# A change to a kernel

A Trainium2 kernel in raw Bass for eight cores. Each change is traced through the code before it is run; then its result is given, and at the end why.

## The inputs

From the reference program:

~~~python
kernel_name = 'mk_recurrent_d2_jaxref_r8_0ba7a1'
~~~

The reference program's inputs, by name, type and shape, before any split over the cores:

~~~text
L0_attn_x: float32 [4, 256, 512]
L0_attn_wq: float32 [512, 512]
L0_attn_wk: float32 [512, 512]
L0_attn_wv: float32 [512, 512]
L0_attn_wo: float32 [512, 512]
L0_ffn_gate_w: float32 [8, 512]
L0_ffn_gate_b: float32 [8]
L0_ffn_expert_w: float32 [8, 512, 512]
L0_ffn_expert_b: float32 [8, 512]
L1_attn_w_qkv: float32 [768, 512]
L1_attn_b_qkv: float32 [768]
L1_attn_w_dense: float32 [512, 512]
L1_attn_b_dense: float32 [512]
L1_ffn_router_w: float32 [4, 512]
L1_ffn_A: float32 [4, 16, 512]
L1_ffn_B: float32 [4, 512, 16]
~~~

## The kernel

This version passes the check below. Parts that the changes do not touch are left out, as marked.

~~~python
from collections import namedtuple
from contextlib import ExitStack
import numpy as np
import concourse.bass as bass
from concourse import mybir
from concourse.alu_op_type import AluOpType as ALU
F32 = mybir.dt.float32
F16 = mybir.dt.float16
BF16 = mybir.dt.bfloat16
U32 = mybir.dt.uint32
ACT = mybir.ActivationFunctionType
AX = mybir.AxisListType
CORES = 8
BATCH, SEQ, C = 4, 256, 512
P = 128
TILES = SEQ // P
CH = C // P
QT = (TILES, 1)
HEADS, HD = 32, 16
KV_HEADS = 8
GROUP = 4
PAIRS = GROUP // 2
GROUPS = HEADS // GROUP
# ... lines 24 to 29 left out
RANK, LORA = 16, 4
# ... lines 31 to 39 left out
LATE = W_QKV0 // 512
# ... lines 41 to 44 left out
SLOTS = 6
# ... lines 46 to 50 left out
def build(nc, a):
    ctx = ExitStack()
    with ctx:
        def sb(name, shape, dt=F32):
            return ctx.enter_context(nc.sbuf_tensor(name, shape, dt))
        def ps(name, shape, dt=F32):
# ... lines 57 to 64 left out
        bias = sb("bias", [P, 2, 512], F16)
# ... lines 66 to 101 left out
        qT1 = w_all[:, LATE + 1].rearrange("p a c (j n) -> p (a c) j n", j=PAIRS)[:, :, :, 0:P]
        qmT = sb("qmT", [P, PAIRS, SEQ], F16)
        p32 = sb("p32", [P, 4 * 512])
        rot, cosx = p32, p32[:, W_QKV1:2 * W_QKV1]
# ... lines 106 to 118 left out
        chosen = sb("chosen", [P, TILES, EXPERTS], F16)
        below = sb("below", [P, TILES, EXPERTS], F16)
# ... lines 121 to 123 left out
        first = sb("first", [P, 1], mybir.dt.int32)
# ... lines 125 to 127 left out
        chosenT = sb("chosenT", [EXPERTS, SEQ], F16)
# ... lines 129 to 134 left out
        mid = sb("mid", [P, LORA * RANK])
        mid16 = sb("mid16", [P, 2, LORA * RANK], F16)
        midT = sb("midT", [P, P], F16)
# ... lines 138 to 142 left out
        tT = psT[:, :].bitcast(F16)
        o_ps = psO[:, 0:TILES * GROUP * (HD + 1)].rearrange("p (t h v) -> p t h v", t=TILES, h=GROUP)
        both = """x_in xn bn mv var rstd xt_ps xt_hi xt_lo proj small rope v_hi v_lo qk_hi qk_lo cleared logits top top_at top_f
            attn at_ps at_hi at_lo out th gated weighed"""
        one = """const x_32 x_out w_hi w_lo ones made masks rot cosx swap flags
            mid_raw chosen chosen_T chosenT permT ranks place slot_of early first perm upper nat_hi nat_lo gather xs_hi xs_lo twice apart mine ffn_in expert mixed y_hi y_lo y_ps resid
            t1 q_t k_t s_ps s_max t2 qm_t st p32 p_hi p_lo p_lo_rest pv recip ident k_low
            r_bias r_exp r_first r_sel r_eg r_sum r_rec r_gate mid mid_hi mid_lo mid_ps midT delta v_ps final
            queries1 keys1 q_in k_in k_first k_rest p32_first off_diag q_again0 k_again0 qk_again1"""
        names = one.split() + [n + l for n in both.split() for l in "01"] + [f"staged{i}" for i in range(SLOTS + EXTRA)]
        s = {n: ctx.enter_context(nc.semaphore("s_" + n)) for n in names}
        block = ctx.enter_context(nc.Block())
        pieces, until = [], {}
        def block_of(e):
            return (e + LATE) % EXPERTS
        def weight(name, dst, src, at, width):
# ... lines 159 to 161 left out
            until[name] = len(pieces)
        def small_weight(name, dst, src):
            pieces.append((dst, src))
            until[name] = len(pieces)
        for part in range(3):
            weight(f"qkv0_{part}", w_all[:, part], a["w_qkv0"][part], 0, 512)
            if part == 0:
                small_weight("small", w_small[:], a["w_small"])
        for e in range(EXPERTS):
            weight(f"exp{e}", w_all[:, block_of(e)], a["w_exp"][e], 0, 512)
        weight("o0", w_o0, a["w_o0"], 0, C)
        small_weight("bias", bias[:], a["bias"])
        weight("kv1", w_qkv1, a["w_kv1"], 512, 256)
        weight("q1", w_qkv1, a["w_q1"], 0, 512)
        small_weight("b", w_b[:], a["w_b"])
        weight("o1", w_o1, a["w_o1"], 0, C)
        N = len(pieces)
# ... lines 179 to 183 left out
        def slot_at(n):
            if n < SLOTS:
                return slots[:, n, :]
            half, n = (late[0], n - SLOTS) if n < SLOTS + 2 else (late[1], n - SLOTS - 2)
            return half[:, SLOT * n:SLOT * (n + 1)]
# ... lines 189 to 200 left out
        E0 = until["exp0"] - 1
        HI_FIRST, HI_LAST = [E0 + k for k in (0, 1, 4, 6, 9, 11, 14, 16)], [E0 + k for k in (0, 3, 5, 8, 10, 13, 15, 17)]
        LO_FIRST, LO_LAST = [E0 - 1] + [E0 + k for k in (1, 3, 5, 8, 10, 13, 15)], HI_FIRST
        class Pieces:
            count = WHOLE
            def until(self, up_to):
                lo, self.count = self.count, max(self.count, up_to)
                return range(lo, self.count)
        def heads(x, lo, hi):
            return x[:, lo:hi].rearrange("p (h d) -> p h d", d=HD)
        def stacks(l, t, part):
            if part == 1:
                return ks0[:, t] if l == 0 else ks1[:, t]
            return qs[0][:, t] if l == 0 else qs[1][:, 0, part // 2 * HEADS // 2:(part // 2 + 1) * HEADS // 2]
        def stacked(l, part, lo, hi):
            src = heads(rot, lo, hi)
# ... lines 217 to 223 stand in the diff
            return t + 1 if l == 0 else TILES - t
        def maxima_before(n):
            return 3 * min(n, GROUPS) + 2 * max(n - GROUPS, 0)
        def score_banks(l):
            return 3 if l == 0 else 2
        start_pe = [("turn", 0, 0), ("keep_warm", 2), ("queries0", 0, 0), ("turn", 0, 1), ("queries0", 0, 1), ("queries0", 1, 0), ("small", 0), ("queries0", 1, 1),
                    ("proj", 0, 0, 1), ("proj", 0, 1, 1), ("proj", 0, 0, 2)]
        start_act = [("turn", 0, 0), ("turn", 0, 1), ("weights", 4), ("natural",), ("proj", 0, 0, 0), ("weights", 5), ("stack", 0, 0, 0), ("proj", 0, 1, 0), ("weights", 7),
                     ("stack", 0, 1, 0), ("proj", 0, 0, 1), ("stack", 0, 0, 1), ("proj", 0, 1, 1), ("again", 0, 1), ("stack", 0, 1, 1), ("again", 1, 1), ("proj", 0, 0, 2), ("weights", 8)]
# ... lines 233 to 248 stand in the diff
        def on_pe(x):
            return x[0] not in OFF_PE
        def out0_bank(t):
            return (2, 1)[t]
        def y_bank(t):
            return (4, 3)[t]
        OUT0_FIRST = (STEPS // 2, STEPS // 2)
        START_BANK = {("queries0", 0, 0): 2, ("queries0", 0, 1): 2, ("queries0", 1, 0): 4, ("queries0", 1, 1): 4, ("turn", 0, 0): 0, ("turn", 0, 1): 1, ("proj", 0, 0, 0): 2, ("proj", 0, 1, 0): 4, ("small", 0): 3, ("proj", 0, 0, 1): 5, ("proj", 0, 1, 1): 6,
                      ("proj", 0, 0, 2): 1, ("keep_warm", 2): 6}
        BETWEEN_BANK = {("turn", 1, 1): 5, ("keep_warm", 4): 0, ("proj", 1, 1, 0): 6, ("turn", 1, 0): 0, ("proj", 1, 1, 1): 1, ("proj", 1, 0, 1): 2, ("queries", 0): 5,
                        ("proj", 1, 1, 2): 6, ("keys", 0): 0, ("small", 1): 5, ("out0", 0): 2, ("out0", 1): 1, ("out0_rest", 0): 2, ("out0_rest", 1): 1,
                        ("y", 0): 4, ("y", 1): 3, ("gate", 0): 4, ("gate", 1): 3}
        def program(job, start, run0, between, run1):
            for x in start:
                job(START_BANK.get(x, 0), *x)
            run0(turns(0))
            for x in between:
                job(BETWEEN_BANK.get(x, 0), *x)
# ... lines 267 to 272 left out
        K_AT = PAIRS * SEQ
        MID_AT = K_AT + 2 * P
        def turned_queries(l):
            w = P * QT[l]
            return tT[:, 0:PAIRS * w].rearrange("p (j n) -> p j n", j=PAIRS)
        def turned_chunk(l):
            return psW[:, 0:P * TILES] if l == 0 else psT[:, K_AT // 2:K_AT // 2 + P * QT[l]]
        def queries(x, pair):
            return qT[x.group % 2][:, pair, :] if x.layer == 0 else qT1[:, x.group, pair, :]
        def keys(x, pair):
# ... lines 283 to 312 left out
        def _(sp):
            for t in range(TILES):
                sp.dma_start(x0[:, t, :], a["x"][:, t, :]).then_inc(s[f"x_in{t}"], 16)
            for i in range(N):
# ... lines 317 to 328 left out
        def _(pool):
# ... lines 330 to 344 left out
            def clear(l):
# ... lines 346 to 355 left out
            clear(0)
# ... lines 357 to 360 left out
                               pattern=[[1, P]], channel_multiplier=-1).then_inc(s["upper"], 1)
            def rms(l, t):
                pool.wait_ge(s[f"var{l}"], done(l, t))
                pool.tensor_tensor(rstd[:, t:t + 1], var_eps[:, t:t + 1], minus_half[:, t:t + 1], ALU.pow).then_inc(s[f"rstd{l}"], 1)
            def job(_, kind, *at):
                if kind == "var":
# ... lines 367 to 372 stand in the diff
                        m = number0(t, part)
                        lo, hi = 512 * m, 512 * (m + 1)
                    else:
                        m, lo, hi = PROJ1[t, part]
                    pool.wait_ge(s[f"qk_hi{l}"], m + 1)
                    dst, src, low = stacks(l, t, part), stacked(l, part, lo, hi), (2 if part == 1 else 1) * HD
                    pool.tensor_tensor(dst[..., low:low + HD], src, dst[..., 0:HD], ALU.subtract).then_inc(s[f"qk_lo{l}"], 1)
# ... lines 380 to 402 left out
            program(job, start_pool, run0, between_pool, run1)
        @block.scalar
        def _(act):
            so_far = Pieces()
            def split(up_to):
                for i in so_far.until(up_to):
                    act.wait_ge(*staged(i))
                    if i == until[f"exp{EXPERTS - 1}"]:
                        act.wait_ge(s["w_lo"], halves(SLOTS + EXTRA))
                    if i == until[f"exp{EXPERTS - LATE - 1}"]:
                        act.wait_ge(s["v_ps"], TILES)
                    dst, src = piece(i)
                    act.activation(dst[:, 0], src, ACT.Copy, scale=WS).then_inc(s["w_hi"], 1)
            def job(bank, kind, *at):
                ps = bank_of[bank]
                half = ps.bitcast(F16)
                if kind in ("weights", "high"):
                    split(*at)
                elif kind == "turn":
                    l, t = at
                    act.wait_ge(s[f"xt_ps{l}"], done(l, t))
# ... lines 424 to 428 left out
                elif kind == "proj":
                    l, t, part = at
                    if l == 0 and part < 2:
# ... lines 432 to 435 left out
                        dst2 = rot[:, 512 * m:512 * (m + 1)].rearrange("p (n two) -> p n two", two=2)
                        act.activation(dst2[:, :, 0], src2[:, :, 1], ACT.Copy, scale=rope0[:, t, 1:2])
                        act.activation(dst2[:, :, 1], src2[:, :, 0], ACT.Copy, scale=rope0[:, t, 2:3]).then_inc(s["rot"], 1)
# ... lines 439 to 441 left out
                    elif part == 1:
                        act.wait_ge(s["cosx"], PROJ1[t, part][0] + 1)
                        act.activation(vs[1][:, t, :, 0:HD], heads(ps, 128, 256), ACT.Copy, scale=OUT).then_inc(s["v_hi1"], 1)
                elif kind == "stack":
                    l, t, part = at
                    if l == 0:
                        m = number0(t, part)
                        lo, hi = 512 * m, 512 * (m + 1)
                    else:
                        m, lo, hi = PROJ1[t, part]
                    dst = stacks(l, t, part)
                    act.wait_ge(s[f"rope{l}"], m + 1)
                    act.activation(dst[..., 0:HD], stacked(l, part, lo, hi), ACT.Copy).then_inc(s[f"qk_hi{l}"], 1)
                    if l == 1:
                        j = 1 if part == 1 else 2
                        act.activation(dst[..., j * HD:(j + 1) * HD], stacked(l, part, lo, hi), ACT.Copy).then_inc(s["qk_again1"], 1)
# ... lines 458 to 474 left out
                    act.activation(y_split[:, 0, t, :], ffn[:, t, :], ACT.Copy, scale=OUT).then_inc(s["y_hi"], 1)
                elif kind == "choose" and at[0] == 1:
                    act.wait_ge(s["r_bias"], 1)
                    act.activation(r_exp[:], logits[1][:, 0, 0:LORA], ACT.Exp, bias=r_bias[:, 0:1]).then_inc(s["r_exp"], 1)
                elif kind == "gate":
# ... lines 480 to 488 stand in the diff
                    act.wait_ge(s["keys1"], at[0] + 1)
                    act.wait_ge(s["off_diag"], 1)
                    src = half.rearrange("p (h n) -> p h n", n=SEQ)[BLK:P]
                    if at[0] == 0:
                        act.activation(kT1[BLK:P, 0:2, 1, :], src[:, 0:2], ACT.Copy).then_inc(s["k_first"], 1)
                        act.activation(kT1[BLK:P, 2:4, 1, :], src[:, 2:4], ACT.Copy).then_inc(s["k_in"], 1)
                    else:
                        act.activation(kT1[BLK:P, first:first + KV_HEADS // 2, 1, :], src, ACT.Copy).then_inc(s["k_rest"], 1)
                elif kind == "mid":
                    act.wait_ge(s["mid_ps"], 1)
                    act.activation(midT[:], half[:, MID_AT:MID_AT + P], ACT.Copy).then_inc(s["midT"], 1)
                elif kind == "delta":
                    act.wait_ge(s["delta"], 1)
# ... lines 502 to 508 left out
            def turned_keys_of(x):
                if x.n > 1:
                    act.wait_ge(s["st"], x.n - 1)
                dst, src = kT[x.group % 2], tT[:, K_AT:K_AT + PAIRS * SEQ].rearrange("p (j n) -> p j n", j=PAIRS)
# ... lines 513 to 536 left out
            def chunk_hi(x):
                l, c = x.layer, x.group // 2
                act.wait_ge(s[f"at_ps{l}"], c + 1)
                act.activation(aT[l][:, 0, c, :], turned_chunk(l), ACT.Copy, scale=XS).then_inc(s[f"at_hi{l}"], 1)
            def run0(these):
                turned(these[0])
                job(4, "proj", 0, 1, 2)
                turned(these[1])
                for k in range(GROUPS):
# ... lines 546 to 548 left out
                    split(HI_FIRST[k])
# ... lines 550 to 557 left out
                    if k:
                        split(HI_LAST[k])
                split(until["bias"])
                job(0, "split_y", 0)
                split(until["q1"] - 1)
                job(0, "split_y", 1)
# ... lines 564 to 571 stand in the diff
                    if k < GROUPS:
                        with_maxima(these[k])
                    if k:
# ... lines 575 to 581 stand in the diff
            act.activation(r_bias[:], minus_half[:, 0:1], ACT.Exp)
            program(job, start_act, run0, between_act, run1)
        @block.vector
        def _(dve):
            def wait_alone(name, value):
                dve.wait_ge(s["const"], 16)
                dve.wait_ge(s[name], value)
            so_far = Pieces()
            def split(up_to):
                for i in so_far.until(up_to):
                    dst, src = piece(i)
                    dve.wait_ge(s["w_hi"], halves(i + 1))
                    dve.scalar_tensor_tensor(out=dst[:, 1], in0=src, scalar=WS, in1=dst[:, 0],
                                             op0=ALU.mult, op1=ALU.subtract).then_inc(s["w_lo"], 1)
            def norm_stats(l, t):
                dve.bn_stats(stats[:, t, :], x0[:, t, :]).then_inc(s[f"bn{l}"], 1)
            def norm_var(l, lo, hi, count):
                dve.wait_ge(s[f"bn{l}"], count)
                for t in range(lo, hi):
                    dve.bn_aggr(mv[:, t, :], stats[:, t, :]).then_inc(s[f"mv{l}"], 1)
                dve.wait_ge(s[f"mv{l}"], count)
                dve.tensor_scalar(var_eps[:, lo:hi], mv[:, lo:hi, 1], EPS, None, ALU.add).then_inc(s[f"var{l}"], 1)
            def norm_x(l, t):
                dve.wait_ge(s[f"rstd{l}"], done(l, t))
# ... lines 606 to 616 left out
            def gate_logits(ps):
                dve.wait_ge(s["small0"], 1)
                for t in range(TILES):
                    dve.scalar_tensor_tensor(out=logits[0][:, t, :], in0=ps[:, EXPERTS * t:EXPERTS * (t + 1)], scalar=OUT,
                                             in1=gate_bias, op0=ALU.mult, op1=ALU.add).then_inc(s["logits0"], 1)
            def choose():
# ... lines 623 to 628 left out
            def slots_of(ps):
# ... lines 630 to 634 left out
                dve.tensor_reduce(slot_of[:], place[:], AX.X, ALU.add).then_inc(s["slot_of"], 1)
                dve.wait_ge(s["early"], 1)
                with nc.allow_low_precision(reason="a whole number up to 8"):
                    dve.tensor_reduce(first[:], early[:], AX.X, ALU.add).then_inc(s["first"], 1)
# ... lines 639 to 642 left out
            def shares(ps):
# ... lines 644 to 647 left out
                dve.tensor_reduce(mine[:, EXPERTS:UNITS], twice[:], AX.X, ALU.add)
                dve.wait_ge(s["apart"], 1)
                dve.tensor_tensor(mine[:, 0:EXPERTS], ps[:, 0:EXPERTS], apart[:], ALU.add).then_inc(s["mine"], 1)
            def router_logits(ps):
                dve.wait_ge(s["small1"], 1)
                dve.tensor_scalar(logits[1][:, 0, 0:LORA], ps[:, 0:LORA], OUT, None, ALU.mult).then_inc(s["logits1"], 1)
                dve.tensor_copy(mid[:], ps[:, LORA:LORA + LORA * RANK]).then_inc(s["mid_raw"], 1)
            def route():
# ... lines 656 to 660 left out
                dve.scalar_tensor_tensor(out=r_sel[:], in0=iota8[:, 0:LORA], scalar=top_f[1][:, 0, 1:2], in1=r_sel[:],
                                         op0=ALU.is_equal, op1=ALU.add).then_inc(s["r_sel"], 1)
            def gates():
# ... lines 664 to 667 left out
                dve.tensor_reduce(r_sum[:], r_exp[:], AX.X, ALU.add).then_inc(s["r_sum"], 1)
# ... lines 669 to 675 left out
                each = mid[:].rearrange("p (e r) -> p e r", e=LORA)
                dve.tensor_tensor(each, each, r_gate[:].unsqueeze(2).broadcast_to([P, LORA, RANK]), ALU.mult).then_inc(s["mid"], 1)
                dve.wait_ge(s["mid"], 1)
                dve.tensor_copy(mid16[:, 0, :], mid[:]).then_inc(s["mid_hi"], 1)
                dve.wait_ge(s["mid_hi"], 1)
                dve.tensor_tensor(mid16[:, 1, :], mid[:], mid16[:, 0, :], ALU.subtract).then_inc(s["mid_lo"], 1)
# ... lines 682 to 691 left out
            def late_values(l, t, ps, lo, hi):
                dve.wait_ge(s[f"v_hi{l}"], done(l, t))
                dve.scalar_tensor_tensor(out=vs[l][:, t, :, HD + 1:VW], in0=heads(ps, lo, hi), scalar=OUT,
                                         in1=vs[l][:, t, :, 0:HD], op0=ALU.mult, op1=ALU.subtract).then_inc(s[f"v_lo{l}"], 1)
            def job(bank, kind, *at):
                ps = bank_of[bank]
                if kind == "weights":
                    split(*at)
                elif kind == "flags":
                    flags()
                elif kind == "var":
                    t, = at
                    norm_var(1, t, t + 1, done(1, t))
                elif kind == "norm1":
                    norm_x(1, *at)
                elif kind == "turn":
                    l, t = at
                    tok = slice(t * P, (t + 1) * P)
                    dve.wait_ge(s[f"xt_hi{l}"], done(l, t))
                    dve.scalar_tensor_tensor(out=xT[:, 1, :, tok], in0=ps.rearrange("p (c n) -> p c n", c=CH), scalar=XS,
                                             in1=xT[:, 0, :, tok], op0=ALU.mult, op1=ALU.subtract).then_inc(s[f"xt_lo{l}"], 1)
# ... lines 713 to 718 left out
                elif kind == "chosen":
                    shares(ps[:, SEL_AT:SEL_AT + TILES * EXPERTS])
                    half = ps.bitcast(F16)
                    dve.wait_ge(s["chosen_T"], 1)
                    dve.tensor_scalar(permT[:], half[:, 0:TILES * SEQ].rearrange("p (t n) -> p t n", t=TILES), XS * WS, None, ALU.mult).then_inc(s["permT"], 1)
                    dve.tensor_scalar(chosenT[:], half[0:EXPERTS, TILES * SEQ:(TILES + 1) * SEQ], XS, None, ALU.mult).then_inc(s["chosenT"], 1)
# ... lines 725 to 729 left out
                elif kind == "small":
                    (gate_logits, router_logits)[at[0]](ps)
                elif kind == "choose":
                    (choose, route)[at[0]]()
# ... lines 734 to 744 left out
                elif kind == "gates":
                    gates()
                elif kind == "proj":
                    l, t, part = at
                    if l == 0 and part < 2:
                        m = number0(t, part)
                        dst = rot[:, 512 * m:512 * (m + 1)]
                        dve.wait_ge(s["rot"], number0(t, part) + 1)
                        dve.scalar_tensor_tensor(out=dst, in0=ps, scalar=rope0[:, t, 0:1], in1=dst,
                                                 op0=ALU.mult, op1=ALU.add).then_inc(s["rope0"], 1)
                    if l == 1:
                        n_h, half = KV_HEADS if part == 1 else HEADS // 2, HD // 2
                        w = HD * n_h
                        m, at_lo, at_hi = PROJ1[t, part]
                        dst = heads(rot, at_lo, at_hi)
                        dve.wait_ge(s["proj1"], m + 1)
                        for lo in (0, half):
                            hi = half - lo
                            last_ = dve.tensor_tensor(dst[:, :, lo:lo + half], heads(ps, 0, w)[:, :, hi:hi + half],
                                                      sin1[:, t, lo:lo + half].unsqueeze(1).broadcast_to([P, n_h, half]), ALU.mult)
# ... lines 765 to 774 stand in the diff
                    t, = at
                    late_values(1, t, bank_of[BETWEEN_BANK["proj", 1, t, 1]], 128, 256)
                elif kind == "expert":
                    u, = at
                    dve.wait_ge(s["expert"], u + 1)
                    if u:
# ... lines 781 to 785 left out
                    dve.scalar_tensor_tensor(out=dst, in0=ps, scalar=mine[:, u:u + 1], in1=dst,
                                             op0=ALU.mult, op1=ALU.add).then_inc(s["mixed"], 1)
                elif kind == "gate":
                    t, = at
                    dve.wait_ge(s["th0"], done(1, t))
                    dve.scalar_tensor_tensor(out=ffn[:, t, :], in0=th[:, t, :], scalar=1.0, in1=ps,
                                             op0=ALU.add, op1=ALU.mult).then_inc(s["gated0"], 1)
                elif kind == "weigh":
                    t, = at
                    ps = bank_of[out0_bank(t)]
                    dve.wait_ge(s["gated0"], done(1, t))
                    dve.wait_ge(s["out0"], done(1, t))
                    dve.scalar_tensor_tensor(out=ffn[:, t, :], in0=ps, scalar=0.5 * OUT * OUT, in1=ffn[:, t, :],
                                             op0=ALU.mult, op1=ALU.mult).then_inc(s["weighed0"], 1)
                elif kind == "resid":
                    t, = at
                    dve.wait_ge(s["weighed0"], done(1, t))
# ... lines 803 to 812 stand in the diff
                    dve.wait_ge(s["keys1"], at[0] + 1)
                    dve.wait_ge(s["off_diag"], 1)
                    if at[0] == 0:
                        dve.tensor_copy(kT1[0:BLK, 0:2, 0, :], half[0:BLK, 0:2]).then_inc(s["k_first"], 1)
                        dve.tensor_copy(kT1[0:BLK, 2:4, 0, :], half[0:BLK, 2:4]).then_inc(s["k_in"], 1)
                    else:
                        dve.tensor_copy(kT1[0:BLK, first:first + KV_HEADS // 2, 0, :], half[0:BLK]).then_inc(s["k_rest"], 1)
                elif kind == "delta":
                    dve.wait_ge(s["th1"], 1)
                    dve.scalar_tensor_tensor(out=th[:, 1, :], in0=th[:, 1, :], scalar=1.0, in1=ps,
                                             op0=ALU.add, op1=ALU.mult).then_inc(s["gated1"], 1)
# ... lines 824 to 828 left out
                elif kind == "add":
                    dve.wait_ge(s["weighed1"], 1)
                    dve.tensor_tensor(result, result, x0[:, 1, :], ALU.add).then_inc(s["final"], 1)
            def k_turned(x):
# ... lines 833 to 835 left out
                dst, src = kT[x.group % 2], tT[:, K_AT:K_AT + PAIRS * SEQ].rearrange("p (j n) -> p j n", j=PAIRS)
                dve.tensor_copy(dst[0:BLK, :, 0, :], src[0:BLK]).then_inc(s["k_t"], 1)
            def maxima(x, lo=0, hi=3):
                at, first, q = maxima_before(x.n), GROUP * x.group, qs[x.layer]
                for j in range(lo, min(hi, score_banks(x.layer))):
                    dve.wait_ge(s["s_ps"], at + j + 1)
                    if x.layer == 0 and j == 0:
                        out, src = q[:, 0, first:first + GROUP, MAXROW], psS[:, at % 2, :].rearrange("p (h k) -> p h k", h=GROUP)
                    else:
                        pair = j - (x.layer == 0)
                        out = q[:, QT[x.layer] - 1, first + PAIRS * pair:first + PAIRS * (pair + 1), MAXROW]
                        src = psS[:, (at + j) % 2, :].rearrange("p (h k) -> p h k", h=PAIRS)
# ... lines 848 to 862 left out
            def low_rest(x):
                lo, hi = low_share(x), 512 * score_banks(x.layer)
                dve.wait_ge(s["p32"], x.n + 1)
                dve.wait_ge(s["pv"], last_low(x))
                dve.tensor_tensor(low_place(x)[:, lo:hi], exact_place(x)[:, lo:hi], high_place(x)[:, lo:hi],
                                  ALU.subtract).then_inc(s["p_lo_rest"], 1)
            def chunk_lo(x):
                l, c = x.layer, x.group // 2
                dve.wait_ge(s[f"at_hi{l}"], c + 1)
                dve.scalar_tensor_tensor(out=aT[l][:, 1, c, :], in0=turned_chunk(l), scalar=XS, in1=aT[l][:, 0, c, :],
                                         op0=ALU.mult, op1=ALU.subtract).then_inc(s[f"at_lo{l}"], 1)
# ... lines 874 to 876 left out
            def run0(these):
# ... lines 878 to 882 left out
                job(4, "proj", 0, 1, 2)
                job(0, "natural")
                for k in range(GROUPS):
# ... lines 886 to 889 left out
                    split(LO_FIRST[k])
# ... lines 891 to 898 left out
                    if k == 1:
                        job(6, "chosen")
                        dve.wait_ge(s["first"], 1)
                        loaded.append(dve.value_load(first[0:1, 0:1], min_val=1, max_val=EXPERTS))
                    split(LO_LAST[k])
                    if k:
                        job(0, "expert", k - 1)
# ... lines 906 to 921 stand in the diff
                    if k + 1 < GROUPS:
                        maxima(these[k + 1])
                    else:
                        low_rest(these[GROUPS - 2])
                    if k > 2 and chunked(these[k - 3]):
# ... lines 927 to 929 left out
                    for x in beside_dve.get(k, []):
# ... lines 931 to 935 left out
                job(1, "delta")
# ... lines 937 to 955 left out
            program(job, start_dve, run0, between_dve, run1)
        @block.tensor
        def _(pe):
            def keep_warm(out, n):
# ... lines 960 to 962 left out
            keep_warm(psO[:], 12)
            pe.wait_ge(s["made"], 1)
            pe.wait_ge(s["masks"], 5)
            def product(out, lhs, t, w, lo, start=True, part=(0, STEPS)):
                at = slice(t * P, (t + 1) * P)
                steps = [(c, i, j) for c in range(CH) for i, j in ((0, 0), (0, 1), (1, 0))]
                for c, i, j in steps[slice(*part)]:
                    last_ = pe.matmul(out, lhs[:, i, c, at], w[:, j, c, lo:lo + out.shape[1]], start=start and (c, i, j) == steps[0],
# ... lines 971 to 987 left out
            def add_row(out, row, at=0):
                for j in range(2):
                    pe.matmul(out, ones[row:row + 1, :], bias[row:row + 1, j, at:at + out.shape[1]], start=j == 0, stop=False)
            def turn_q(x):
                q, g, w = qs[x.layer], x.group, QT[x.layer]
                for j in range(PAIRS):
# ... lines 994 to 998 left out
            def turn_qk(x):
# ... lines 1000 to 1009 left out
                for t in range(TILES):
                    for j in range(PAIRS):
# ... lines 1012 to 1014 left out
            def scores(x, lo=0, hi=3):
# ... lines 1016 to 1020 left out
                elif k == 0:
                    pe.wait_ge(s["q_in"], 1)
# ... lines 1023 to 1025 left out
                elif k == GROUPS // 2:
                    pe.wait_ge(s["q_in"], 2)
# ... lines 1028 to 1048 left out
            def scores_t(x):
# ... lines 1050 to 1056 left out
                if l == 0:
                    for j in range(PAIRS):
# ... lines 1059 to 1061 left out
                        for h in range(2):
                            pe.matmul(out[:, h, :], keys(x, j)[:, h, 0:P], qmT[:, j, :], start=False, stop=True, skip_group_check=True)
                else:
                    for j in range(PAIRS):
                        for h in range(2):
                            pe.matmul(place[:, 0, P * (2 * j + h):P * (2 * j + h + 1)], keys(x, j)[:, h, 0:P], qmT[:, j, 0:P],
# ... lines 1068 to 1072 left out
                for j in range(PAIRS):
                    for h in range(2):
                        last = pe.matmul(bank[:, P * (2 * j + h):P * (2 * j + h + 1)], keys(x, j)[:, h, P:SEQ],
# ... lines 1076 to 1103 left out
            def turn_chunk(x):
# ... lines 1105 to 1108 left out
                elif g > 1:
                    pe.wait_ge(s[f"at_lo{l}"], g // 2)
# ... lines 1111 to 1114 left out
            def taken(kind, *at):
                if kind == "turn":
                    return s[f"xt_lo{at[0]}"], done(*at)
                if kind == "small":
                    return (s["logits0"], TILES) if at[0] == 0 else (s["mid_raw"], 1)
                if kind == "proj":
                    l, t, part = at
                    if l == 1:
                        return (s["v_lo1"], done(1, t)) if part == 1 else (s["rope1"], PROJ1[t, part][0] + 1)
# ... lines 1124 to 1126 left out
                if kind in ("queries", "keys"):
                    return (s["q_in"], at[0] + 1) if kind == "queries" else (s[("k_in", "k_rest")[at[0]]], 2)
                if kind == "out0_rest":
                    return s["weighed0"], done(1, at[0])
                if kind == "y":
                    return s["gated0"], done(1, at[0])
# ... lines 1133 to 1138 left out
                return s[{"chosen": "chosenT", "mid": "midT", "delta": "gated1", "out1": "weighed1"}[kind]], 1
# ... lines 1140 to 1143 left out
            def job(bank, kind, *at, lo=0, hi=STEPS):
# ... lines 1145 to 1147 left out
                half = ps.bitcast(F16)
                if lo == 0 and kind != "out0_rest" and not (kind == "queries0" and at[1] == 1):
                    free(bank)
                if hi == STEPS and kind not in ("out0", "keep_warm") and not (kind == "queries0" and at[1] == 0):
# ... lines 1152 to 1155 left out
                if kind == "turn":
                    l, t = at
                    pe.wait_ge(s[f"xn{l}"], done(l, t))
                    for c in range(CH):
                        last_ = pe.transpose(ps[:, c * P:(c + 1) * P], xn[:, t, c * P:(c + 1) * P], ident32)
                    last_.then_inc(s[f"xt_ps{l}"], 1)
                elif kind == "small":
                    l, = at
                    pe.wait_ge(s["w_lo"], halves(until["small"]))
                    pe.wait_ge(s[f"xt_lo{l}"], TILES)
                    for i in range(QT[l]):
                        width = EXPERTS if l == 0 else W_SMALL - ROUTER_AT
                        last_ = product(ps[:, width * i:width * (i + 1)], xT, i + TILES - QT[l], w_small, (0, ROUTER_AT)[l])
                    last_.then_inc(s[f"small{l}"], 1)
                elif kind == "proj":
                    l, t, part = at
                    if l == 0:
                        if part:
                            for at_lo, at_hi, late_ in ((0, STEPS // 2, 1), (STEPS // 2, STEPS, 0)):
                                if lo < at_hi and at_lo < hi:
                                    pe.wait_ge(s["w_lo"], halves(until[f"qkv0_{part}"] - late_))
                                    if part == 1:
                                        pe.wait_ge(s["xt_lo0"], t + 1)
                                    last_ = product(ps, xT, t, w_all[:, part], 0, part=(max(lo, at_lo), min(hi, at_hi)))
                        else:
                            last_ = whole_product(ps, t)
                        if hi == STEPS:
                            last_.then_inc(s["v_ps"] if part == 2 else s["proj0"], 1)
                    else:
                        w, row, b_at, w_at = (256, B_KV, 0, 512) if part == 1 else (256, B_Q, 128 * part, 128 * part)
                        pe.wait_ge(s["w_lo"], halves(until["kv1" if part == 1 else "q1"]))
                        pe.wait_ge(s["xt_lo1"], done(1, t))
# ... lines 1188 to 1216 left out
                elif kind == "chosen":
# ... lines 1218 to 1221 left out
                    for n in range(TILES):
                        for t in range(TILES):
                            at = SEQ * n + t * P
                            pe.transpose(half[:, at:at + P], perm[:, t, n * P:(n + 1) * P], ident16[:])
                    for t in range(TILES):
                        at = SEQ * TILES + t * P
                        last_ = pe.transpose(half[0:EXPERTS, at:at + P], chosen[:, t, :], ident16[:])
                    last_.then_inc(s["chosen_T"], 1)
                elif kind == "expert":
                    u, = at
                    pe.wait_ge(s["w_lo"], halves(until[f"exp{min(u, EXPERTS - 1)}"]))
# ... lines 1233 to 1236 left out
                elif kind == "y":
                    t, = at
                    pe.wait_ge(s["w_lo"], halves(until["bias"]))
# ... lines 1240 to 1244 left out
                    for j in range(2):
                        pe.matmul(ps, chosenT[:, at], bias[0:EXPERTS, j, :], start=j == 0, stop=False)
# ... lines 1247 to 1250 left out
                elif kind == "out0":
                    t, = at
                    pe.wait_ge(s["w_lo"], halves(until["o0"]))
# ... lines 1254 to 1256 left out
                elif kind == "out0_rest":
                    t, = at
                    pe.wait_ge(s["at_lo0"], CH)
                    product(ps, aT[0], t, w_o0, 0, part=(OUT0_FIRST[t], STEPS)).then_inc(s["out0"], 1)
                elif kind == "keep_warm":
                    keep_warm(ps, *at)
                elif kind == "queries":
                    hf, = at
                    pe.wait_ge(s["qk_lo1"], PROJ1[1, 2 * hf][0] + 1)
                    pe.wait_ge(s["qk_again1"], PROJ1[1, 2 * hf][0] + 1)
# ... lines 1267 to 1270 left out
                    last_.then_inc(s["queries1"], 1)
                elif kind == "keys":
                    hf, = at
                    pe.wait_ge(s["qk_lo1"], PROJ1[0, 1][0] + 1)
                    pe.wait_ge(s["qk_again1"], PROJ1[0, 1][0] + 1)
# ... lines 1276 to 1280 left out
                elif kind == "mid":
                    pe.wait_ge(s["mid_lo"], 1)
                    pe.transpose(half[:, MID_AT:MID_AT + P], mid16[:].rearrange("p a n -> p (a n)"), ident16[:]).then_inc(s["mid_ps"], 1)
                elif kind == "delta":
                    pe.wait_ge(s["w_lo"], halves(until["b"]))
# ... lines 1286 to 1289 left out
                    last_.then_inc(s["delta"], 1)
                elif kind == "out1":
                    pe.wait_ge(s["w_lo"], halves(until["o1"]))
                    pe.wait_ge(s["at_lo1"], hi // 3)
# ... lines 1294 to 1297 left out
            def run0(these):
# ... lines 1299 to 1306 left out
                for k in range(GROUPS):
# ... lines 1308 to 1323 left out
                    if k == 1:
                        job(6, "chosen")
                        pe.wait_ge(s["first"], 1)
# ... lines 1327 to 1376 left out
def kernel(**inputs):
# ... lines 1378 to 1387 left out
    bias = np.zeros((P, 512), np.float32)
    bias[B_EXP:B_EXP + EXPERTS] = v["L0_ffn_expert_b"]
    bias[B_O] = v["L1_attn_b_dense"]
    bias[B_Q] = v["L1_attn_b_qkv"][order][:512]
# ... lines 1392 to 1407 left out
    for core in range(CORES):
        b, half = divmod(core, TILES)
# ... lines 1410 to 1426 left out
~~~

## The check

Each version is built for the chip and then run in the instruction-level simulator with its race detector on. The run must end, and the outputs must be finite and agree with the reference within bounds. A version can fail by a data race, a semaphore race, a deadlock, NaN or inf, wrong values, a read of memory that it has not written, or a refusal by the build. The simulator fills memory that was never written with NaN and refuses most reads of bytes that still belong to an earlier tile.

## Change 1, to the kernel above

~~~diff
--- before.py
+++ after.py
@@ -217,7 +217,7 @@
             return src.unsqueeze(2).broadcast_to([P, KV_HEADS, 2, HD]) if l == 1 and part == 1 else src
         def turns(l):
             return [Turn(l, g, GROUPS * l + g) for g in range(GROUPS)]
-        PROJ1 = {(1, 1): (0, 512, 640), (1, 0): (1, 0, 256), (1, 2): (2, 256, 512), (0, 1): (3, 640, 768)}
+        PROJ1 = {(1, 1): (0, 512, 640), (1, 0): (1, 0, 256), (0, 1): (2, 640, 768), (1, 2): (3, 256, 512)}
         def number0(t, part):
             return TILES * part + t
         def done(l, t):
@@ -233,16 +233,18 @@
         start_dve = [("turn", 0, 0), ("flags",), ("turn", 0, 1), ("weights", 4), ("proj", 0, 0, 0), ("weights", 5), ("again", 0, 0), ("proj", 0, 1, 0),
                      ("weights", 6), ("proj", 0, 0, 1), ("weights", 7), ("again", 1, 0), ("small", 0), ("proj", 0, 1, 1), ("choose", 0), ("proj", 0, 0, 2)]
         start_pool = [("stack", 0, 0, 0), ("stack", 0, 1, 0), ("stack", 0, 0, 1), ("stack", 0, 1, 1)]
-        between_pe = [("out0_rest", 1), ("y", 0), ("out0", 0), ("out0_rest", 0), ("turn", 1, 1), ("keep_warm", 4), ("proj", 1, 1, 1), ("proj", 1, 1, 0), ("turn", 1, 0),
-                      ("proj", 1, 1, 2), ("proj", 1, 0, 1), ("queries", 0), ("keys", 0), ("small", 1)]
-        between_act = [("gate", 1), ("gate", 0), ("high", N), ("turn", 1, 1), ("stack", 1, 1, 1), ("stack", 1, 1, 0), ("turn", 1, 0), ("proj", 1, 1, 1),
-                       ("stack", 1, 1, 2), ("stack", 1, 0, 1), ("proj", 1, 0, 1), ("queries", 0), ("keys", 0)]
-        between_dve = [("gate", 1), ("weigh", 1), ("resid", 1), ("var", 1), ("gate", 0), ("norm1", 1), ("weights", until["q1"] - 1), ("turn", 1, 1), ("weights", until["q1"]), ("weigh", 0), ("resid", 0), ("var", 0),
-                       ("proj", 1, 1, 1), ("norm1", 0), ("proj", 1, 1, 0), ("turn", 1, 0), ("proj", 1, 1, 2), ("late_values", 1), ("proj", 1, 0, 1), ("weights", until["b"]), ("late_values", 0), ("keys", 0), ("small", 1)]
-        between_pool = [("clear", 1), ("var", 1), ("var", 0), ("stack", 1, 1, 1), ("stack", 1, 1, 0), ("stack", 1, 1, 2), ("stack", 1, 0, 1)]
+        between_pe = [("out0_rest", 1), ("y", 0), ("out0", 0), ("out0_rest", 0), ("turn", 1, 1), ("keep_warm", 4), ("proj", 1, 1, 1), ("small", 1), ("turn", 1, 0),
+                      ("proj", 1, 1, 0), ("proj", 1, 0, 1), ("queries", 0), ("proj", 1, 1, 2), ("keys", 0)]
+        between_act = [("gate", 1), ("high", until["b"]), ("gate", 0), ("turn", 1, 1), ("high", N), ("stack", 1, 1, 1), ("proj", 1, 1, 1), ("turn", 1, 0),
+                       ("stack", 1, 1, 0), ("stack", 1, 0, 1), ("queries", 0), ("proj", 1, 0, 1), ("keys", 0), ("choose", 1), ("stack", 1, 1, 2)]
+        between_dve = [("gate", 1), ("weigh", 1), ("resid", 1), ("var", 1), ("gate", 0), ("norm1", 1), ("weigh", 0), ("turn", 1, 1), ("resid", 0), ("var", 0), ("weights", until["q1"]), ("norm1", 0),
+                       ("proj", 1, 1, 1), ("small", 1), ("turn", 1, 0), ("proj", 1, 1, 0), ("late_values", 1), ("proj", 1, 0, 1), ("choose", 1), ("late_values", 0), ("proj", 1, 1, 2),
+                       ("keys", 0), ("weights", until["b"])]
+        between_pool = [("clear", 1), ("var", 1), ("var", 0), ("rope", 1, 1, 1), ("stack", 1, 1, 1), ("rope", 1, 1, 0), ("stack", 1, 1, 0),
+                        ("rope", 1, 0, 1), ("stack", 1, 0, 1), ("rope", 1, 1, 2), ("stack", 1, 1, 2)]
         beside_pe = {0: [(6, "keys", 1), (0, "queries", 1)], 5: [(7, "mid")]}
-        beside_act = {0: [(6, "keys", 1)], 3: [(0, "choose", 1)], 5: [(7, "mid")], 8: [(1, "delta")]}
-        beside_dve = {0: [(6, "keys", 1), (0, "queries", 1)], 1: [(0, "weights", N - 1)], 2: [(0, "choose", 1)], 4: [(0, "gates")], 5: [(0, "weights", N)]}
+        beside_act = {0: [(0, "queries", 1)], 5: [(7, "mid")], 8: [(1, "delta")]}
+        beside_dve = {0: [(0, "gates")], 1: [(6, "keys", 1)], 2: [(0, "weights", N - 1)], 5: [(0, "weights", N)]}
         end = [(2, "out1"), (2, "add")]
         bank_of = [psW, psS[:, 0, :], psS[:, 1, :], psB[:, 0, :], psB[:, 1, :], psB[:, 2, :], psO[:], psT[:]]
         OFF_PE = ("again", "gates", "add", "weights", "choose", "split_y", "late_values")
@@ -367,6 +369,11 @@
                     rms(1, *at)
                 elif kind == "clear":
                     clear(*at)
+                elif kind == "rope":
+                    m, lo, hi = PROJ1[at[1:]]
+                    pool.wait_ge(s["swap"], m + 1)
+                    pool.wait_ge(s["cosx"], m + 1)
+                    pool.tensor_tensor(rot[:, lo:hi], cosx[:, lo:hi], rot[:, lo:hi], ALU.add).then_inc(s["rope1"], 1)
                 elif kind == "stack":
                     l, t, part = at
                     if l == 0:
@@ -480,9 +487,10 @@
                         t, = at
                         act.wait_ge(s["y_ps"], done(1, t))
                         act.activation(th[:, t, :], ps, ACT.Tanh, scale=0.5 * OUT).then_inc(s["th0"], 1)
-                elif kind == "queries" and at[0] == 0:
-                    act.wait_ge(s["queries1"], 1)
-                    act.activation(qT1[:, 0:GROUPS // 2, :, :], half.rearrange("p (g j n) -> p g j n", j=PAIRS, n=P),
+                elif kind == "queries":
+                    first = at[0] * GROUPS // 2
+                    act.wait_ge(s["queries1"], at[0] + 1)
+                    act.activation(qT1[:, first:first + GROUPS // 2, :, :], half.rearrange("p (g j n) -> p g j n", j=PAIRS, n=P),
                                    ACT.Copy).then_inc(s["q_in"], 1)
                 elif kind == "keys":
                     first = at[0] * KV_HEADS // 2
@@ -564,8 +572,7 @@
                 chunk_hi(these[GROUPS - 1])
                 split(until["q1"])
             def run1(these):
-                for x in beside_act[0]:
-                    job(*x)
+                job(6, "keys", 1)
                 for k in range(GROUPS + 1):
                     if k:
                         softmax(these[k - 1], 0)
@@ -575,7 +582,7 @@
                         softmax(these[k - 1], 1)
                     if k > 2 and chunked(these[k - 3]):
                         chunk_hi(these[k - 3])
-                    for x in beside_act.get(k, []) if k else []:
+                    for x in beside_act.get(k, []):
                         job(*x)
                 chunk_hi(these[GROUPS - 1])
             act.wait_ge(s["masks"], 1)
@@ -765,10 +772,6 @@
                         last_.then_inc(s["swap"], 1)
                         dve.tensor_tensor(heads(cosx, at_lo, at_hi), heads(ps, 0, w),
                                           cos1[:, t, :].unsqueeze(1).broadcast_to([P, n_h, HD]), ALU.mult).then_inc(s["cosx"], 1)
-                        dve.wait_ge(s["swap"], m + 1)
-                        dve.wait_ge(s["cosx"], m + 1)
-                        dve.tensor_tensor(rot[:, at_lo:at_hi], cosx[:, at_lo:at_hi], rot[:, at_lo:at_hi],
-                                          ALU.add).then_inc(s["rope1"], 1)
                     if l == 0 and part == 2:
                         late_values(0, t, ps, 0, 512)
                 elif kind == "late_values":
@@ -803,10 +806,6 @@
                     dve.tensor_tensor(x0[:, t, :], x0[:, t, :], ffn[:, t, :], ALU.add).then_inc(s["resid"], 1)
                     dve.wait_ge(s["resid"], done(1, t))
                     norm_stats(1, t)
-                elif kind == "queries" and at[0] == 1:
-                    dve.wait_ge(s["queries1"], 2)
-                    dve.tensor_copy(qT1[:, GROUPS // 2:GROUPS, :, :],
-                                    ps.bitcast(F16).rearrange("p (g j n) -> p g j n", j=PAIRS, n=P)).then_inc(s["q_in"], 1)
                 elif kind == "keys":
                     half = ps.bitcast(F16).rearrange("p (h n) -> p h n", n=SEQ)
                     first = at[0] * KV_HEADS // 2
@@ -906,16 +905,16 @@
                         if k + 1 == GROUPS:
                             low_rest(these[k])
                         outputs(these[k - 1])
-                split(until["o0"] - 1)
+                split(until["o0"])
                 job(0, "expert", GROUPS - 1)
-                split(until["o0"])
+                split(until["bias"])
                 job(0, "split_y", 0)
                 job(7, "expert", EXPERTS)
                 outputs(these[GROUPS - 1])
-                split(until["bias"])
                 job(0, "split_y", 1)
+                split(until["kv1"])
                 chunk_lo(these[GROUPS - 1])
-                split(until["kv1"])
+                split(until["q1"] - 1)
             def run1(these):
                 maxima(these[0])
                 for k in range(GROUPS):
~~~

### Trace

1. The diff, hunk by hunk.
 - `PROJ1`: (0,1) gets number 2 and (1,2) number 3; the column ranges are unchanged.
 - `between_*` lists: new job orders on PE, ACT, DVE and Pool. `("small", 1)` moves ahead of `("turn", 1, 0)` on PE and DVE, `("choose", 1)` moves into the between part, and Pool gains four `rope` jobs. `BETWEEN_BANK` is untouched (turn 1,1, small 1 and queries 0 on bank 5; turn 1,0 and keys 0 on bank 0; proj 1,1,0 and 1,1,2 on bank 6).
 - `beside_*`: queries 1 goes to ACT, and DVE keys 1 moves to k = 1.
 - Pool `rope`: `rot` += `cosx`, waits on `swap` and `cosx`, increments `rope1`. The matching DVE block is removed.
 - ACT `queries` handles both halves (`qT1`, `q_in`); the DVE `queries` 1 job is removed.
 - ACT run1: keys 1 is called up front, and beside jobs run at every k.
 - DVE run0 tail: the limits of `split` move.

2. Numbering. The DVE order of layer-1 projections is (1,1), (1,0), (0,1), (1,2), so m = 0, 1, 2, 3. PE issues them in the same order. Pool ropes and stacks, and the ACT stacks, follow it too. `queries` 0 waits for `qk_lo1` 2, `keys` 0 for 3, and `queries` 1 for 4. These counts fit the new numbers.

3. Pool rope operands: `pool.tensor_tensor(rot[:, lo:hi], cosx[:, lo:hi], rot[:, lo:hi], ALU.add)`. Both inputs are views of `p32` made by `sb`, so they are SBUF and not PSUM, which GpSimd cannot access. `swap` is incremented by the second of two sine products on DVE, `cosx` by the cosine product. Pool waits for both at m+1, so every written column is ready. The sum overwrites `rot` at the same indices it reads. ACT and Pool stacks read `rot` later, ACT after `rope1` >= m+1 and Pool after `qk_hi1` >= m+1. That path closes.

4. Does removing the DVE waits on `swap` and `cosx` let bank 1 be reused too soon? `taken` for part 1 is `v_lo1`. DVE `late_values` waits for `v_hi1`, whose ACT producer first executes `act.wait_ge(s["cosx"], PROJ1[t, part][0] + 1)`. Thus ACT reads the bank after DVE's cosine read, and `v_lo1` follows both. For parts 0 and 2, `taken` is `rope1`, which Pool raises only after `swap` and `cosx`. Closed.

5. `q_in`: previously ACT and DVE each gave one increment; now ACT gives both, in the order 0 then 1. PE's wait for 1 and its wait for 2 can only be met in that order. Value 2 still means both halves are copied. Closed.

6. PE between order, walked from `turn 1,1`. Bank 5 receives the transposes and `xt_ps1` becomes 1. ACT `turn 1,1` waits for `xt_ps1` >= `done(1, 1)` = 2 - 1 = 1. DVE `turn 1,1` waits for `xt_hi1` >= 1 and ends with `.then_inc(s[f"xt_lo{l}"], 1)`, so `xt_lo1` = 1. PE then runs `keep_warm` and `proj 1,1,1`, whose wait `pe.wait_ge(s["xt_lo1"], done(1, t))` is for 1 and is met.

7. PE's next job is `("small", 1)`. Can all its waits be met at that place? Its printed body, which the diff does not touch, is:
 `pe.wait_ge(s["w_lo"], halves(until["small"]))`
 `pe.wait_ge(s[f"xt_lo{l}"], TILES)`
 The small weights are an early piece, so the first wait is no concern. In the second, `TILES = SEQ // P` = 256 // 128 = 2, so PE needs `xt_lo1` >= 2. The product itself reads only tile `i + TILES - QT[1]` = 0 + 2 - 1 = 1, for which a value of 1 would do, but the wait names 2.

8. Who raises `xt_lo1` from 1 to 2? The printed increment is at the end of the DVE `turn` job, once per tile, and `done(1, 0)` = 2 as the target for tile 0 agrees with one increment per turn. Tile 0's turn on DVE starts with `dve.wait_ge(s[f"xt_hi{l}"], done(l, t))`, that is, `xt_hi1` >= 2. The matching ACT turn starts with `act.wait_ge(s[f"xt_ps{l}"], done(l, t))`, that is, `xt_ps1` >= 2. That value comes only from the second PE `turn`, `last_.then_inc(s[f"xt_ps{l}"], 1)` for (1, 0). In the new `between_pe`, `("turn", 1, 0)` stands directly after `("small", 1)`.

9. Could PE pass the blocked wait and reach the turn? The wait sits on PE's own instruction stream, in front of the turn. The Trainium skill's TensorE page allows only a pull-ahead of LDWEIGHTS and keeps MATMULs in program order, and a transpose is a MATMUL there. So the chain closes on itself: PE `small 1` needs `xt_lo1` 2, which needs DVE `turn 1,0`, then ACT `turn 1,0`, then PE `turn 1,0`, which is behind PE `small 1`.

10. Is there a second edge that blocks independently? In `between_dve`, `("small", 1)` also precedes `("turn", 1, 0)`, and `router_logits` begins `dve.wait_ge(s["small1"], 1)`. `small1` is raised by the product that PE cannot start. DVE therefore halts there as well and never reaches `turn 1,0`. In the old list, `("small", 1)` was the last job of `between_pe`, after `("turn", 1, 0)`, which is why a wait for 2 was harmless.

11. Might an omitted line supply the second increment? Lines 713 to 718 of the DVE job are left out. However, `taken("turn", 1, 1)` is `xt_lo1` at `done(1, 1)` = 1 and `proj 1,1,1` also reads 1 as tile 1 ready. A count of 2 meaning both tiles is the kernel's convention, so a second increment before the second turn does not fit.

12. Remaining places, briefly. Bank 5 now runs turn 1,1, small 1, queries 0, each freed through `taken` (`xt_lo1` 1, `mid_raw` 1, `q_in` 1). DVE `keys 1` at k = 1 comes after `maxima(these[2])` while bank 6 is still held by the keys. Whether PE issues `scores` for group 2 before it writes `psO` lies in omitted lines and stays open. ACT `high N` is issued before `stack 1,1,1` and depends on staged pieces whose slot rule is omitted. Apart from bank 5's turn 1,1 and its freeing, none of these is reached before the stop in step 7, except possibly ACT's split.

13. Weighing. The wait for `TILES` in `small` combined with the new order holds on every schedule: no wait or job order depends on data, and the cycle lies in printed lines. It comes before attention of layer 1. No printed access met earlier is unordered, and the rope operands are legal. The forecast is that PE, ACT, DVE and Pool stop in the between part, a deadlock on `xt_lo1` stuck at 1.

Verdict before the run: it deadlocks (chance of passing: 3 in 100).

### Result

The version deadlocked.

~~~text
DeadlockException: Deadlock detected!
simulate(): machine quiescent with 54 timeline(s) still parked — deadlock:
  core 0 I-117: parked on SemWait { wait: SyncWait { sync_type: semaphore, id: 170, ant_name: Some("s_final"), wait_mode: sem_ge_imm, wait_value: Some(1), wait_reg: None }, receive_overhead_ns: 0 }
  core 0 I-203: parked on SemWait { wait: SyncWait { sync_type: semaphore, id: 110, ant_name: Some("s_swap"), wait_mode: sem_ge_imm, wait_value: Some(2), wait_reg: None }, receive_overhead_ns: 8 }
  core 0 I-2446: parked on SemWait { wait: SyncWait { sync_type: semaphore, id: 199, ant_name: Some("s_xt_lo1"), wait_mode: sem_ge_imm, wait_value: Some(2), wait_reg: None }, receive_overhead_ns: 29 }
[cut]
~~~

## Trying a fix

Steps 7 to 10 found it: `s_xt_lo1` parked at 2 is the `TILES` wait in PE's `small`, and `s_swap` parked at 2 is Pool's second `rope`, starved by DVE. The wait must name only the tile read: 1 in layer 1, 2 in layer 0, which is `QT[l]`.

~~~diff
--- before.py
+++ after.py
@@ -1162,5 +1162,5 @@
                     l, = at
                     pe.wait_ge(s["w_lo"], halves(until["small"]))
-                    pe.wait_ge(s[f"xt_lo{l}"], TILES)
+                    pe.wait_ge(s[f"xt_lo{l}"], QT[l])
                     for i in range(QT[l]):
                         width = EXPERTS if l == 0 else W_SMALL - ROUTER_AT
~~~

Layer 1's `small` reads only tile 1, which is turned first, so a count of 1 covers it; layer 0 still waits for 2. PE can then reach `turn` (1, 0), whose writes touch the other tile's columns. `mid_raw` frees bank 5 before `queries` 0. The remaining risk is `keys` 1 on DVE at k = 1, while `psO` is held, since PE's order there is left out. That risk is moderate, so a pass is more likely than not. Chance of passing: 82 in 100.

The patched version passed the check.

The run confirms that the lowered wait ends the deadlock, and no race is reported in the new order; no chip ran it. It cures the fault and gives up no part of the change: layer 0 still waits for 2. `QT[l]` counts tiles, so its 1 fits layer 1 only because tile 1 is turned first. `keys` 1 at k = 1 passed too, though PE's order there stays unprinted. No printed line shows another place to mend.

## Why change 1 failed

The rule comes from the code: a wait that stands on an engine before the only producer chain of its count cannot be met. In the original kernel `("small", 1)` was the last PE job in `between_pe`, after both turns, so a wait for 2 was harmless although layer 1 reads one tile. The Trainium skill's page on debugging hangs lists unsatisfiable waits as a cause, so a chip would be expected to hang too; not run.

The trace in hindsight. The forecast was right. Steps 7 to 9 decided it and hold. Step 10 asks about an independent block; DVE's halt follows from the same PE wait, and the patched version keeps that DVE order. Step 8 takes ACT's `xt_hi1` increment on trust, its line being left out, and step 11 infers from convention over left-out DVE lines. The message's wait for 2 on `s_xt_lo1` settles step 11, since a second increment would have met it. It does not show ACT's line, but the cycle closes without it: DVE's `small 1` waits for PE's `small 1` and stands before DVE's `turn 1,0`. Step 12 left `keys 1` on bank 6 and ACT's `high N` open. The patched version keeps both and ends without deadlock or reported race in the simulator.

To carry over. When a job is moved earlier among per-engine job lists, recount each semaphore value its body waits for against the increments produced before its new place, and check whether the producer of the missing count now stands behind that wait on the same engine, or behind a wait on another engine that only work after that wait can meet.
